# A change to a kernel

A Trainium2 kernel in raw Bass for eight cores. Each change is traced through the code before it is run; then its result is given, and at the end why.

## The inputs

From the reference program:

~~~python
kernel_name = 'mk_recurrent_d1_jaxref_2048_cb9241'
def setup_inputs(seed: int = 0):
    np.random.seed(seed)
    _w = jnp.asarray
    def _L0_attn_setup():
        import jax, jax.numpy as jnp
        import numpy as np
        B, L, DM, H, N = (4, 4096, 2048, 32, 128)
        HD = DM // H
        key = jax.random.key(seed)
        ks = jax.random.split(key, 6)
        x = jax.random.normal(ks[0], (B, L, DM), dtype=jnp.float32)
        Wx = jax.random.normal(ks[1], (DM, 2 * N + H), dtype=jnp.float32) * 0.02
        Wg = jax.random.normal(ks[2], (DM, DM), dtype=jnp.float32) * 0.02
        bg = jnp.zeros((DM,), dtype=jnp.float32)
        Wo = jax.random.normal(ks[3], (DM, DM), dtype=jnp.float32) * 0.02
        A = -1.0 + 0.1 * jax.random.normal(ks[4], (H, N), dtype=jnp.float32)
        Dp = jnp.ones((H,), dtype=jnp.float32)
        return {'x': x, 'Wx': Wx, 'Wg': Wg, 'bg': bg, 'Wo': Wo, 'A': A, 'Dp': Dp}
    _L0_attn_in = _L0_attn_setup()
    def _L0_ffn_setup():
        import jax, jax.numpy as jnp
        import numpy as np
        DIM = 2048
        INNER = 8192
        EPS_RMS = 1e-06
        EPS_Q = 1e-05
        def simple_rms_norm(x, dim):
            rms = jnp.sqrt(jnp.mean(x * x, axis=-1, keepdims=True) + EPS_RMS)
            return x / rms * dim ** (-0.5)
        def activation_quant(x):
            scale = 127.0 / jnp.clip(jnp.max(jnp.abs(x), axis=-1, keepdims=True), EPS_Q)
            return jnp.clip(jnp.round(x * scale), -128, 127) / scale
        def weight_quant(w):
            return jnp.sign(w) * jnp.mean(jnp.abs(w))
        def bit_linear(x, w, b, dim_in):
            x_norm = simple_rms_norm(x, dim_in)
            x_q = activation_quant(x_norm)
            w_q = weight_quant(w)
            return jnp.einsum('bsd,od->bso', x_q, w_q) + b
        key = jax.random.key(seed)
        k1, k2, k3, k4, k5 = jax.random.split(key, 5)
        bound1 = 1.0 / np.sqrt(DIM)
        bound2 = 1.0 / np.sqrt(INNER)
        return {'x': jax.random.normal(k1, (4, 2048, DIM), dtype=jnp.float32), 'w1': jax.random.uniform(k2, (INNER, DIM), jnp.float32, -bound1, bound1), 'b1': jax.random.uniform(k3, (INNER,), jnp.float32, -bound1, bound1), 'w2': jax.random.uniform(k4, (DIM, INNER), jnp.float32, -bound2, bound2), 'b2': jax.random.uniform(k5, (DIM,), jnp.float32, -bound2, bound2)}
    _L0_ffn_in = _L0_ffn_setup()
    _d = {
        "L0_attn_x": _L0_attn_in["x"],
        "L0_attn_Wx": _L0_attn_in["Wx"],
        "L0_attn_Wg": _L0_attn_in["Wg"],
        "L0_attn_bg": _L0_attn_in["bg"],
        "L0_attn_Wo": _L0_attn_in["Wo"],
        "L0_attn_A": _L0_attn_in["A"],
        "L0_attn_Dp": _L0_attn_in["Dp"],
        "L0_ffn_w1": _L0_ffn_in["w1"],
        "L0_ffn_b1": _L0_ffn_in["b1"],
        "L0_ffn_w2": _L0_ffn_in["w2"],
        "L0_ffn_b2": _L0_ffn_in["b2"],
    }
    _x0 = _d["L0_attn_x"]
    _d["L0_attn_x"] = jax.random.normal(jax.random.fold_in(jax.random.key(seed), 1), (4, 2048, 2048), dtype=_x0.dtype)
    del _x0
    return _d
~~~

## The kernel

This version passes the check below. Parts that the changes do not touch are left out, as marked.

~~~python
import numpy as np
import ml_dtypes
from contextlib import ExitStack
import concourse.bass as bass
import concourse.mybir as mybir
from concourse.bass_utils import run_bass_kernel_spmd
F32 = mybir.dt.float32
BF16 = mybir.dt.bfloat16
I32 = mybir.dt.int32
AF = mybir.ActivationFunctionType
ALU = mybir.AluOpType
AX = mybir.AxisListType
B_, T, D = 4, 2048, 2048
H, N, HD = 32, 128, 64
INNER = 8192
TOWN = 1024
NCORES = 8
SQD = float(np.sqrt(D))
MAGIC = 12582912.0
def build_program():
    nc = bass.Bass("TRN2", target_bir_lowering=False)
    def dram(name, shape, dt, kind="ExternalInput"):
        return nc.dram_tensor(name, shape, dt, kind=kind).ap()
# ... lines 24 to 33 left out
    w2_hbm = dram("w2blk", [64, 128, 2048], F32)
# ... lines 35 to 39 left out
    out_hbm = dram("out", [TOWN, D], F32, "ExternalOutput")
# ... lines 41 to 43 left out
    al2_hbm = dram("al2sc", [1, 128], F32, "Internal")
    EARLY = [[], [(0, 0), (0, 1)], [(0, 2)], [(0, 3), (1, 0)], [(0, 4), (1, 1), (1, 2)],
             [(0, 5), (1, 3), (1, 4)], [(0, 6), (1, 5), (1, 6)], [(0, 7), (1, 7)]]
    GROUPS = [g for tile in EARLY for g in tile] + [(ib, t) for ib in range(2, 16) for t in range(8)]
    BLOCK_END = [max(n for n, g in enumerate(GROUPS) if g[0] == ib) + 1 for ib in range(16)]
    def early_groups(L):
        first = sum(len(g) for g in EARLY[:L])
        return range(first, first + len(EARLY[L]))
    def other_tile(n):
        return 8 + (n - 16) // 2 if 16 <= n < 32 and n % 2 == 0 else None
    def proj_step(n):
        return n - 33 if 33 <= n < 37 else None
    def unit_of(n):
        return n - 38 if 38 <= n < 38 + 64 else None
    def gate_of(n):
        return n - 107 if 107 <= n < 123 else None
    ORDER2 = []
# ... lines 61 to 64 left out
    SIGNS2 = [sum(s for _, s, _ in ORDER2[:i + 1]) for i in range(len(ORDER2))]
    SUMS2 = [sum(a for _, _, a in ORDER2[:i + 1]) for i in range(len(ORDER2))]
    PLACE2 = {q: i for i, (q, sign, _) in enumerate(ORDER2) if sign}
    LAST_SUM = max(i for i in range(len(ORDER2)) if ORDER2[i][2])
    def sums_upto(q):
        return [i for i in range(PLACE2[q] + 1) if ORDER2[i][2]]
    def f2_tile_end(db, t):
        return 8 * (16 * db + 15) + t + 1 if db < 3 else 8 * 60 + 4 * (t + 1)
    with ExitStack() as ctx:
        base = nc.sbuf_base
        base = (base + 31) // 32 * 32
        def sb(name, at, cols, dt):
            return nc.alloc_sbuf_tensor_at(name, [128, cols], dt, offset=base + at)
        KB = 1024
# ... lines 79 to 87 left out
        alphas = sb("alphas", 1760, 96, F32)
        aw1 = sb("aw1", 2176, 128, F32)
# ... lines 90 to 107 left out
        Cfm = sb("Cfm", 174 * KB, TOWN, F32)
# ... lines 109 to 111 left out
        d_t = [sb(f"d{i}", (134 + 4 * i) * KB, TOWN, F32) for i in range(6)]
# ... lines 113 to 117 left out
        yfB = sb("yfB", 158 * KB, 16 * TOWN, BF16)
# ... lines 119 to 121 left out
        sev = [sb("sev0", 138 * KB, 512, F32), sb("sev1", 140 * KB, 512, F32), sb("sev2", 4 * KB, 512, F32)]
# ... lines 123 to 126 left out
        w2f = [sb(f"w2f{i}", (70 + 8 * i) * KB, 2048, F32) for i in range(3)]
        sg2 = [sb(f"sg2_{i}", (94 + 4 * i) * KB, 2048, BF16) for i in range(6)]
        b2B = sb("b2B_t", 118 * KB, D, F32)
        al2B = sb("al2B", 3584, 128, F32)
        zb8 = [sb(f"zb{i}", (126 + 2 * i) * KB, 512, F32) for i in range(8)]
        zb = zb8[:4]
# ... lines 133 to 136 left out
        pm = ctx.enter_context(nc.psum_tensor("pm", [128, 4096], F32))
        pmb = pm.bitcast(BF16)
        def S(name):
            return ctx.enter_context(nc.semaphore(name))
# ... lines 141 to 154 left out
        eB_set, e_set, hi_set, lo_set, C_set = S("eB_set"), S("e_set"), S("hi_set"), S("lo_set"), S("C_set")
        pu_done, dm_done, ln_done, ex_done, dd_done = S("pu_done"), S("dm_done"), S("ln_done"), S("ex_done"), S("dd_done")
        sc_done, yp_done, py_done = S("sc_done"), S("yp_done"), S("py_done")
# ... lines 158 to 165 left out
        wo_in = [S(f"wo_in{i}") for i in range(2)]
        wo_done, sev_done = S("wo_done"), S("sev_done")
        s_out = [S(f"s_out{i}") for i in range(3)]
        w2_in = [S(f"w2_in{i}") for i in range(3)]
        sgn2, abs2, f2_done = S("sgn2"), S("abs2"), S("f2_done")
        ev2_dve, ev2_act = S("ev2_dve"), S("ev2_act")
        S2_out = [S(f"S2_out{i}") for i in range(8)]
        al2_v, al2_out, al2_in = S("al2_dve"), S("al2_out"), S("al2_in")
        b2_in = S("b2_in")
        z_in = [S(f"z_in{i}") for i in range(4)]
# ... lines 176 to 178 left out
        fz_done, si_done, ms_done, ax_done = S("fz_done"), S("si_done"), S("ms_done"), S("ax_done")
        o_out = [S(f"o_out{i}") for i in range(4)]
        block = ctx.enter_context(nc.Block())
        def bank(b):
            return pm[:, b * 512:(b + 1) * 512]
        def bank_bf(b):
            return pmb[:, b * 1024:(b + 1) * 1024]
        def s_place(v):
            return sin[v % 2] if v < 24 else sin8[v - 24]
        def x_place(v):
            return xin[v % 2] if v < 24 else xin8[v - 24] if v < 28 else (sin + xin)[v - 28]
        def s_ready(v):
            return (s_in[v % 2], 16 * (v // 2 + 1)) if v < 24 else (s8_in[v - 24], 16)
        def x_ready(v):
            return (xf_in[v % 2], 16 * (v // 2 + 1)) if v < 24 else (x8_in[v - 24], 16)
        def wo_of(t):
            return range((0, 10, 18, 25, 32)[min(t, 4)], (10, 18, 25, 32, 32)[min(t, 4)])
        def by_chunks(dst, i, half):
            return dst.rearrange("p (k t) -> p k t", k=16)[:, 8 * half:8 * half + 8, i * 128:(i + 1) * 128]
        def src_bank(b):
            return bank_bf(b).rearrange("p (k t) -> p k t", k=8)
        @block.sync
        def _(e):
# ... lines 202 to 225 left out
            e.wait_ge(z_done, 32)
            def final_loads(v):
                db, t = v // 8, v % 8
                if v == 0:
                    for i in range(8):
                        e.wait_ge(S2_out[i], 16 * 3)
                if db < 3:
                    if v >= 4:
                        e.wait_ge(o_out[v % 4], 16 * (v // 4))
                    e.dma_start(out=zb[v % 4][:], in_=S2_hbm[v]).then_inc(z_in[v % 4], 16)
                    if v >= 2:
                        e.wait_ge(ms_done, v - 1)
                elif v == 24:
                    e.wait_ge(sgn2, 64)
                e.dma_start(out=s_place(v)[:], in_=s_hbm[v]).then_inc(s_ready(v)[0], 16)
                if 2 <= v < 24:
                    e.wait_ge(ax_done, v - 1)
                if v == 28:
                    e.wait_ge(ax_done, 24)
                e.dma_start(out=x_place(v)[:],
                            in_=x_hbm[TOWN + t * 128:TOWN + (t + 1) * 128, db * 512:(db + 1) * 512]
                            ).then_inc(x_ready(v)[0], 16)
            vs = list(range(24))
            for i, (q, sign, summed) in enumerate(ORDER2):
                if i >= 3:
                    e.wait_ge(sgn2, SIGNS2[i - 3])
                    e.wait_ge(abs2, SUMS2[i - 3])
                e.dma_start(out=w2f[i % 3][:], in_=w2_hbm[q]).then_inc(w2_in[i % 3], 16)
                if i == 8:
                    e.wait_ge(q2_done, 64)
                    for j in range(3):
                        e.wait_ge(s_out[j], 16 * (11, 11, 10)[j])
                    e.dma_start(out=b2B[:], in_=b2B_hbm).then_inc(b2_in, 16)
                if i == LAST_SUM + 2:
                    e.wait_ge(al2_v, 1)
                    e.dma_start(out=al2_hbm.rearrange("o p -> p o"), in_=alphas[:, 81:82]).then_inc(al2_out, 16)
                    e.wait_ge(al2_out, 16)
                    e.dma_start(out=al2B[:], in_=al2_hbm.broadcast_to([128, 128])).then_inc(al2_in, 16)
                if sign and q >= 53:
                    for v in vs[2 * (q - 53):2 * (q - 53) + 2]:
                        final_loads(v)
            for v in range(22, 32):
                final_loads(v)
            for b in range(4):
                e.wait_ge(o_out[b], 16 * 8)
        @block.scalar
        def _(e):
# ... lines 273 to 275 left out
            def sign1(q):
                ib = q // 4
                if q % 4 == 0 and ib >= 2:
                    e.wait_ge(f1_done, BLOCK_END[ib - 2])
                e.wait_ge(w1_in[q % 3], 16 * (q // 3 + 1))
                e.activation(out=sl[ib % 2][:, (q % 4) * 2048:(q % 4 + 1) * 2048], in_=w1f[q % 3][:],
                             func=AF.Sign).then_inc(sgn1, 1)
            def store1(n):
                ib, t = GROUPS[n]
                e.wait_ge((ev1_dve, ev1_act)[n % 2], n // 2 + 1)
                e.dma_start(out=S1_hbm[t, ib], in_=ev1[n % 4][:]).then_inc(s1_out[n % 4], 16)
            def evict1(n):
                if n % 2:
                    e.wait_ge(f1_done, n + 1)
                    if n >= 4:
                        e.wait_ge(s1_out[n % 4], 16 * (n // 4))
                    e.activation(out=ev1[n % 4][:], in_=bank(n % 4), func=AF.Copy).then_inc(ev1_act, 1)
                    store1(n - 1)
                    store1(n)
            def own_sums(L):
                o = 24 * (L % 2)
                e.wait_ge(x_in[L % 2], 16 * (L // 2 + 1))
                if L >= 2:
                    e.wait_ge(tr_done, 2 * (L - 1))
                    e.wait_ge(nb_done, L - 1)
                e.activation(out=xnb[L % 2][:], in_=xt[L % 2][:], func=AF.Identity,
                             accum_out=ls[:, o:o + 1]).then_inc(ln_a, 1)
                e.wait_ge(ln_a, 2 * L + 1)
                e.activation(out=xnb[L % 2][:], in_=xt[L % 2][:], func=AF.Square,
                             accum_out=ls[:, o + 1:o + 2]).then_inc(ln_a, 1)
            def normed(L):
                o = 24 * (L % 2)
                e.wait_ge(nb_done, L + 1)
                if L >= 8:
                    e.wait_ge(tr_done, 2 * (L - 1))
                else:
                    e.wait_ge(ln_a, 2 * L + 2)
                e.activation(out=xnb[L % 2][:], in_=xt[L % 2][:], func=AF.Identity, scale=ls[:, o + 10:o + 11],
                             bias=ls[:, o + 12:o + 13]).then_inc(xn_done, 1)
            def evict_xn(L):
                e.wait_ge(tr_done, 2 * L + 1)
                e.activation(out=by_chunks(xnT_ow if L < 8 else xnT_ot, L % 8, 0), in_=src_bank(4),
                             func=AF.Copy).then_inc(evx_a, 1)
            own_sums(0)
            for L in range(8):
# ... lines 321 to 330 left out
                for half in range(2):
                    e.wait_ge(trk_done, 2 * L + half + 1)
                    e.activation(out=by_chunks(k1T, L, half), in_=src_bank(6 + half), func=AF.Copy).then_inc(evk, 1)
            for n in early_groups(7):
                evict1(n)
            for j in range(4):
                sign1(8 + j)
            def project(p):
# ... lines 339 to 341 left out
                if p == 0:
                    e.wait_ge(xn_done, 16)
                e.activation(out=eB[:, c0:c0 + 512], in_=bank(6), func=AF.Exp).then_inc(eB_set, 1)
                e.wait_ge(pE_done, p + 1)
                if p >= 1:
                    e.wait_ge(lo_set, p)
                if idx < 2:
                    e.activation(out=etmp[:64], in_=bank(7)[:64], func=AF.Exp, bias=maskc[:64, 0:1]).then_inc(e_set, 1)
                else:
                    e.activation(out=etmp[:64], in_=bank(7)[:64], func=AF.Exp).then_inc(e_set, 1)
            def unit(r):
                h, d, a = r // 2, d_t[r % 6], a_t[r % 3]
                e.wait_ge(dm_done, r + 1)
                e.activation(out=d[:], in_=d[:], func=AF.Ln, bias=1.0).then_inc(ln_done, 1)
                e.wait_ge(ln_done, r + 1)
                if r >= 3:
                    e.wait_ge(sc_done, r - 2)
                e.activation(out=a[:], in_=d[:], func=AF.Exp, scale=At[:, h:h + 1]).then_inc(ex_done, 1)
                e.wait_ge(ex_done, r + 1)
                e.activation(out=d[:], in_=d[:], func=AF.Square).then_inc(dd_done, 1)
            for n in range(16, 128):
                L, p, r, c = other_tile(n), proj_step(n), unit_of(n), gate_of(n)
# ... lines 364 to 375 left out
                if c is not None:
                    e.wait_ge(pg_done, c + 1)
                    if c >= 1:
                        e.wait_ge(yf_done, c)
                    e.activation(out=gt[:], in_=pm[:, 3072:4096], func=AF.Sigmoid, bias=bgc[:, c:c + 1]).then_inc(gt_done, 1)
                if n % 2 == 0 and n // 8 < 15:
                    sign1(4 * (n // 8 + 1) + (n % 8) // 2)
                evict1(n)
            def wo_evict(u):
                e.wait_ge(wo_done, u + 1)
                if u >= 3:
                    e.wait_ge(s_out[u % 3], 16 * (u // 3))
                e.activation(out=sev[u % 3][:], in_=bank(u % 4), func=AF.Copy).then_inc(sev_done, 1)
                e.wait_ge(sev_done, u + 1)
                e.dma_start(out=s_hbm[u], in_=sev[u % 3][:]).then_inc(s_out[u % 3], 16)
            for t in range(8):
                us = list(wo_of(t))
                for c in range(4):
                    n = 4 * t + c
                    rc = row[:, c * 2048:(c + 1) * 2048]
                    e.wait_ge(z_done, n + 1)
                    e.activation(out=rc, in_=rc, func=AF.Gelu).then_inc(ge_done, 1)
                for c in range(4):
                    n = 4 * t + c
# ... lines 400 to 406 left out
                    if c == 0 and t == 1:
                        for i in range(4):
                            e.wait_ge(s1_out[i], 16 * 32)
                    if c == 0 and t == 4:
                        e.wait_ge(wo_done, 32)
                    e.activation(out=k2T[t][:, 0:2048], in_=row[:, c * 2048:(c + 1) * 2048], func=AF.Square,
                                 accum_out=hs[:, c:c + 1]).then_inc(sq2_done, 1)
                    for u in us[3 * c:3 * c + 3]:
                        wo_evict(u)
                if t == 7:
                    for q in range(2):
                        e.wait_ge(w2_in[q], 16)
                        e.activation(out=sg2[q][:], in_=w2f[q][:], func=AF.Sign).then_inc(sgn2, 1)
                for p in range(8):
                    n = 8 * t + p
                    e.wait_ge(tp_done, n + 1)
                    e.activation(out=k2T[t][:, p * 1024:(p + 1) * 1024], in_=bank_bf(4 + n % 2), func=AF.Copy).then_inc(tev_done, 1)
            def store_out(v):
                e.wait_ge(ax_done, v + 1)
                e.dma_start(out=out_hbm[(v % 8) * 128:(v % 8 + 1) * 128, (v // 8) * 512:(v // 8 + 1) * 512],
                            in_=zb[v % 4][:]).then_inc(o_out[v % 4], 16)
            def silu(v):
                e.wait_ge(fz_done, v + 1)
                e.activation(out=zb[v % 4][:], in_=zb[v % 4][:], func=AF.Silu).then_inc(si_done, 1)
            for db in range(4):
                for q in range(16 * db + 5, min(64, 16 * db + 21)) if db else range(2, 21):
                    i = PLACE2[q]
                    e.wait_ge(w2_in[i % 3], 16 * (i // 3 + 1))
                    if q < 6:
                        e.wait_ge(q2_done, 64)
                    else:
                        e.wait_ge(f2_done, 8 * (q - 5))
                    e.activation(out=sg2[q % 6][:], in_=w2f[i % 3][:], func=AF.Sign).then_inc(sgn2, 1)
                    if q >= 54:
                        for v in (2 * (q - 54), 2 * (q - 54) + 1):
                            silu(v)
                            if v >= 2:
                                store_out(v - 2)
                if db < 3:
                    for t in range(1, 8, 2):
                        v = 8 * db + t
# ... lines 448 to 450 left out
                        else:
                            for i in range(2):
                                e.wait_ge(s_out[i], 16 * 11)
                        e.activation(out=zb8[v % 8][:], in_=bank(t), func=AF.Copy).then_inc(ev2_act, 1)
            for v in range(20, 32):
                silu(v)
                store_out(v - 2)
            for v in range(30, 32):
                store_out(v)
        @block.vector
        def _(e):
            ns = 0
            e.memset(onesf[:], 1.0).then_inc(ones_set, 1)
            def abs_sum1(q):
                e.wait_ge(w1_in[q % 3], 16 * (q // 3 + 1))
                e.reduce_sum(out=aw1[:, q:q + 1], in_=w1f[q % 3][:], axis=AX.X, apply_absolute_value=True).then_inc(abs1, 1)
            def evict1(n):
                if n % 2 == 0:
                    e.wait_ge(f1_done, n + 1)
                    if n >= 4:
                        e.wait_ge(s1_out[n % 4], 16 * (n // 4))
                    e.tensor_copy(ev1[n % 4][:], bank(n % 4)).then_inc(ev1_dve, 1)
            def evict_xn(L):
                e.wait_ge(tr_done, 2 * L + 2)
                e.tensor_copy(by_chunks(xnT_ow if L < 8 else xnT_ot, L % 8, 1), src_bank(5)).then_inc(evx_d, 1)
            def extremes(L):
                o = 24 * (L % 2)
                e.wait_ge(x_in[L % 2], 16 * (L // 2 + 1))
                e.reduce_max(out=ls[:, o + 2:o + 3], in_=xt[L % 2][:], axis=AX.X).then_inc(mm_done, 1)
                e.tensor_reduce(out=ls[:, o + 3:o + 4], in_=xt[L % 2][:], axis=AX.X, op=ALU.min).then_inc(mm_done, 1)
            extremes(0)
            for L in range(8):
                o = 24 * (L % 2)
                def c_(i, w=1):
                    return ls[:, o + i:o + i + w]
# ... lines 486 to 560 left out
            def other_bias(L):
                o = 24 * (L % 2)
                e.wait_ge(pw_done, L + 1)
                e.scalar_tensor_tensor(out=ls[:, o + 12:o + 13], in0=ls[:, o + 4:o + 5], scalar=-1.0,
                                       in1=ls[:, o + 10:o + 11], op0=ALU.mult, op1=ALU.mult).then_inc(nb_done, 1)
            def project(p):
                idx = (2, 3, 0, 1)[p]
                c0 = idx * 512
                e.wait_ge(e_set, p + 1)
                e.tensor_copy(ehl[:64, c0:c0 + 512], etmp[:64]).then_inc(hi_set, 1)
                e.wait_ge(hi_set, p + 1)
                e.tensor_sub(ehl[32:64, c0:c0 + 512], etmp[32:64], ehl[32:64, c0:c0 + 512]).then_inc(lo_set, 1)
                if idx >= 2:
                    e.wait_ge(pC_done, p + 1)
                    e.tensor_copy(Cfm[:, p * 512:(p + 1) * 512], bank(6)).then_inc(C_set, 1)
            def product(r):
                if r == 0:
                    e.wait_ge(eB_set, 4)
                    e.wait_ge(pE_done, 4)
                if r >= 6:
                    if r % 2:
                        e.wait_ge(py_done, (r - 5) // 2)
                    else:
                        e.wait_ge(sc_done, r - 4)
                half = r % 2
                e.wait_ge(pu_done, r + 1)
                e.tensor_mul(d_t[r % 6][:], eB[:, half * TOWN:(half + 1) * TOWN], pm[:, 2048:3072]).then_inc(dm_done, 1)
            def scan(r):
                d = d_t[r % 6]
                e.wait_ge(ex_done, r + 1)
                e.wait_ge(dd_done, r + 1)
                if r % 2:
                    e.wait_ge(sc_done, r)
                e.tensor_tensor_scan(out=d[:], data0=a_t[r % 3][:], data1=d[:],
                                     initial=d_t[(r - 1) % 6][:, TOWN - 1:TOWN] if r % 2 else 0.0,
                                     op0=ALU.mult, op1=ALU.add).then_inc(sc_done, 1)
            for n in range(16, 128):
                L, p, r, c = other_tile(n), proj_step(n), unit_of(n), gate_of(n)
                if n == 16:
                    e.wait_ge(const_in, 16 * 6)
# ... lines 601 to 610 left out
                    product(r)
                if 38 + 2 <= n < 38 + 66:
                    scan(n - 40)
                if n == 106:
                    e.wait_ge(py_done, 32)
                    e.tensor_copy(yhl[:64], pm[:64, 3072:4096]).then_inc(yhi_set, 1)
                    e.wait_ge(yhi_set, 1)
                    e.tensor_sub(yhl[32:64], pm[32:64, 3072:4096], yhl[32:64]).then_inc(ylo_set, 1)
                if c is not None:
# ... lines 620 to 625 left out
                    e.wait_ge(gt_done, c + 1)
                    e.tensor_mul(yfB[:, c * TOWN:(c + 1) * TOWN], sf[:], gt[:]).then_inc(yf_done, 1)
                if n % 2 == 0 and n // 8 < 15:
                    abs_sum1(4 * (n // 8 + 1) + (n % 8) // 2)
                evict1(n)
                if n == 120:
                    e.wait_ge(abs1, 64)
                    e.reduce_sum(out=alphas[:, 82:83], in_=aw1[:, 0:64], axis=AX.X).then_inc(al_v, 1)
            e.wait_ge(al_p, 1)
            e.tensor_scalar(out=a1col[:, 0:8], in0=qsm[:, 64:72], scalar1=bank(4)[:, 0:1],
# ... lines 636 to 638 left out
            for t in range(8):
# ... lines 640 to 648 left out
                e.wait_ge(mx_done, 4 * t + 4)
                e.reduce_max(out=hs[:, 8:9], in_=hs[:, 4:8], axis=AX.X).then_inc(hst, 1)
                e.wait_ge(sq2_done, 4 * t + 4)
                e.reduce_sum(out=hs[:, 9:10], in_=hs[:, 0:4], axis=AX.X).then_inc(hst, 1)
                e.wait_ge(hst, 6 * t + 2)
                e.tensor_scalar(out=hs[:, 11:12], in0=hs[:, 9:10], scalar1=1.0, scalar2=1e-6 * INNER,
# ... lines 655 to 676 left out
            for db in range(3):
                for i in sums_upto(16 * db + 20)[done:]:
                    q = ORDER2[i][0]
                    e.wait_ge(w2_in[i % 3], 16 * (i // 3 + 1))
                    e.reduce_sum(out=aw1[:, 64 + q:65 + q], in_=w2f[i % 3][:], axis=AX.X,
                                 apply_absolute_value=True).then_inc(abs2, 1)
                    done += 1
                for t in range(0, 8, 2):
                    v = 8 * db + t
                    e.wait_ge(f2_done, f2_tile_end(db, t))
                    if v >= 8:
                        e.wait_ge(S2_out[v % 8], 16 * (v // 8))
                    else:
                        for i in range(2):
                            e.wait_ge(s_out[i], 16 * 11)
                    e.tensor_copy(zb8[v % 8][:], bank(t)).then_inc(ev2_dve, 1)
            e.wait_ge(abs2, 64)
            e.reduce_sum(out=alphas[:, 81:82], in_=aw1[:, 64:128], axis=AX.X).then_inc(al2_v, 1)
            e.wait_ge(al2_in, 16)
            e.reduce_sum(out=alphas[:, 83:84], in_=al2B[:], axis=AX.X).then_inc(al2_v, 1)
            e.wait_ge(al2_v, 2)
            e.tensor_scalar(out=a1col[:, 16:24], in0=a1col[:, 8:16], scalar1=alphas[:, 83:84],
                            scalar2=1.0 / (127.0 * INNER * D), op0=ALU.mult, op1=ALU.mult).then_inc(al2_v, 1)
            e.wait_ge(al2_v, 3)
            e.wait_ge(b2_in, 16)
            def times_s(v):
                e.wait_ge(si_done, v + 1)
                e.wait_ge(*s_ready(v))
                e.tensor_mul(zb[v % 4][:], zb[v % 4][:], s_place(v)[:]).then_inc(ms_done, 1)
            for v in range(32):
                db, t = v // 8, v % 8
                if db < 3:
                    e.wait_ge(z_in[v % 4], 16 * (v // 4 + 1))
                    src = zb[v % 4][:]
                else:
                    e.wait_ge(f2_done, f2_tile_end(3, t))
                    e.wait_ge(o_out[v % 4], 16 * (v // 4))
                    src = bank(t)
                e.scalar_tensor_tensor(out=zb[v % 4][:], in0=src, scalar=a1col[:, 16 + t:17 + t],
                                       in1=b2B[:, db * 512:(db + 1) * 512], op0=ALU.mult, op1=ALU.add).then_inc(fz_done, 1)
                if v >= 1:
                    times_s(v - 1)
            times_s(31)
        @block.tensor
        def _(e):
            def group1(n):
                ib, t = GROUPS[n]
                if n >= 4:
                    e.wait_ge((ev1_dve, ev1_act)[n % 2], n // 2 - 1)
                if ib < 2:
                    e.wait_ge(evk, 2 * (t + 1))
                for k in range(16):
                    if k % 4 == 0 and (n < 16 or t == 0):
                        e.wait_ge(sgn1, 4 * ib + k // 4 + 1)
                    m = e.matmul(bank(n % 4), k1T[:, k * TOWN + t * 128:k * TOWN + (t + 1) * 128],
                                 sl[ib % 2][:, k * 512:(k + 1) * 512], start=(k == 0), stop=(k == 15))
                m.then_inc(f1_done, 1)
            def turn(L):
                e.wait_ge(xn_done, L + 1)
                for half in range(2):
                    if L >= 1:
                        e.wait_ge((evx_a, evx_d)[half], L)
                    for k in range(8 * half, 8 * half + 8):
                        m = e.transpose(bank_bf(4 + half)[:, (k % 8) * 128:(k % 8 + 1) * 128],
                                        xnb[L % 2][:, k * 128:(k + 1) * 128], eyeb[:])
                    m.then_inc(tr_done, 1)
# ... lines 743 to 755 left out
            def project(p):
# ... lines 757 to 764 left out
                else:
                    e.wait_ge(C_set, min(p, 2))
                    e.wait_ge(eB_set, p)
                    e.wait_ge(e_set, p)
# ... lines 769 to 778 left out
            def spread(r):
                h, half = r // 2, r % 2
                if r == 0:
                    e.wait_ge(lo_set, 4)
                    e.wait_ge(sel_in, 32)
                else:
                    e.wait_ge(dm_done, r)
                for tc in range(2):
                    m = e.matmul(bank(4 + tc), bsel[:64, h * 128:(h + 1) * 128],
                                 ehl[:64, half * TOWN + tc * 512:half * TOWN + (tc + 1) * 512], start=True, stop=True)
                m.then_inc(pu_done, 1)
            def y_sum(h):
                if h == 0:
                    e.wait_ge(eB_set, 4)
                    e.wait_ge(e_set, 4)
                e.wait_ge(yp_done, h + 1)
                for tc in range(2):
                    m = e.matmul(bank(6 + tc)[:64], onehot[:, 31 - h:95 - h],
                                 d_t[(2 * h + 1) % 6][:, tc * 512:(tc + 1) * 512], start=(h == 0), stop=(h == H - 1))
                m.then_inc(py_done, 1)
# ... lines 799 to 817 left out
            for n in range(16, 128):
# ... lines 819 to 830 left out
                if n == 125:
                    e.wait_ge(sf_done, 16)
                    e.wait_ge(al_v, 1)
                    e.wait_ge(ones_set, 1)
                    e.matmul(bank(4)[:, 0:1], onesf[:], alphas[:, 82:83], start=True, stop=True).then_inc(al_p, 1)
            def wo_group(u):
                db, t = u // 8, u % 8
# ... lines 838 to 841 left out
                    e.wait_ge(yf_done, 16)
                if t == 0:
                    e.wait_ge(wo_in[db % 2], 16 * (db // 2 + 1))
                if u >= 4:
                    e.wait_ge(sev_done, u - 3)
                for k in range(16):
                    m = e.matmul(bank(u % 4), yfB[:, k * TOWN + t * 128:k * TOWN + (t + 1) * 128],
                                 WoB[db % 2][:, k * 512:(k + 1) * 512], start=(k == 0), stop=(k == 15))
                m.then_inc(wo_done, 1)
            for t in range(8):
# ... lines 852 to 863 left out
            def group2(q, t):
                db, g = q // 16, q % 16
                if q == 0:
                    e.wait_ge(tev_done, 64)
                    e.wait_ge(sev_done, 32)
                elif g == 0:
                    e.wait_ge((ev2_dve, ev2_act)[t % 2], 4 * (db - 1) + t // 2 + 1)
                for c in range(4):
                    ic = 4 * g + c
                    m = e.matmul(bank(t), k2T[t][:, ic * 128:(ic + 1) * 128], sg2[q % 6][:, c * 512:(c + 1) * 512],
                                 start=(ic == 0), stop=(ic == 63))
                m.then_inc(f2_done, 1)
            for q in range(60):
                e.wait_ge(sgn2, q + 1)
                for t in range(8):
                    group2(q, t)
            e.wait_ge(sgn2, 64)
            for t in range(8):
                for q in range(60, 64):
                    group2(q, t)
        @block.gpsimd
        def _(e):
            def x_load(L):
                r0 = TOWN + L * 128 if L < 8 else (L - 8) * 128
                e.dma_start(out=xt[L % 2][:], in_=x_hbm[r0:r0 + 128, :]).then_inc(x_in[L % 2], 16)
# ... lines 889 to 914 left out
            def wg_load(c):
                e.dma_start(out=WgB[c % 3][:], in_=Wg_hbm[c]).then_inc(wg_in[c % 3], 16)
            e.wait_ge(pE_done, 4)
            wg_load(0)
            for h in range(H):
                e.wait_ge(sc_done, 2 * h + 2)
                if h == 0:
                    e.wait_ge(C_set, 2)
                d = d_t[(2 * h + 1) % 6]
                e.tensor_mul(d[:], d[:], Cfm[:]).then_inc(yp_done, 1)
            wg_load(1)
            wg_load(2)
            def wo_load(db):
                if db >= 2:
                    e.wait_ge(wo_done, 8 * (db - 1))
                e.dma_start(out=WoB[db % 2].rearrange("p (k c) -> p k c", k=16),
                            in_=Wo_hbm[:, db * 512:(db + 1) * 512].rearrange("(k p) c -> p k c", p=128)
                            ).then_inc(wo_in[db % 2], 16)
# ... lines 933 to 946 left out
                e.tensor_tensor(out=hs[:, 10:11], in0=hs[:, 11:12], in1=pexp[:, 0:1], op=ALU.pow).then_inc(pw2_done, 1)
                if t == 0:
                    wo_load(3)
            for db in range(3):
                for t in range(8):
                    v = 8 * db + t
                    e.wait_ge((ev2_dve, ev2_act)[t % 2], 4 * db + t // 2 + 1)
                    e.dma_start(out=S2_hbm[v], in_=zb8[v % 8][:]).then_inc(S2_out[v % 8], 16)
            for v in range(32):
                e.wait_ge(ms_done, v + 1)
                e.wait_ge(*x_ready(v))
                e.tensor_add(zb[v % 4][:], zb[v % 4][:], x_place(v)[:]).then_inc(ax_done, 1)
    return nc
def host_inputs(full):
    x = np.asarray(full["L0_attn_x"], np.float32)
    Wx = np.asarray(full["L0_attn_Wx"], np.float32)
    WxP = np.concatenate([Wx[:, :N], Wx[:, 2 * N:], Wx[:, 2 * N:], Wx[:, N:2 * N]], axis=1)
    WxP = np.ascontiguousarray(WxP.reshape(16, 128, 320).transpose(1, 0, 2)).reshape(128, 16 * 320)
    Wg = np.asarray(full["L0_attn_Wg"], np.float32)
    Wgb = np.ascontiguousarray(Wg.reshape(16, 128, 16, 128).transpose(2, 1, 0, 3)).reshape(16, 128, 2048)
    bg = np.asarray(full["L0_attn_bg"], np.float32)
    Wo = np.ascontiguousarray(np.asarray(full["L0_attn_Wo"], np.float32))
    A = np.asarray(full["L0_attn_A"], np.float32)
    Dp = np.asarray(full["L0_attn_Dp"], np.float32)
    w1 = np.asarray(full["L0_ffn_w1"], np.float32)
    b1 = np.asarray(full["L0_ffn_b1"], np.float32)
    w2 = np.asarray(full["L0_ffn_w2"], np.float32)
    b2 = np.asarray(full["L0_ffn_b2"], np.float32)
    At = np.ascontiguousarray(A.T)
    Dpc = np.ascontiguousarray(np.repeat(Dp, HD).reshape(16, 128).T)
    bgc = np.ascontiguousarray(bg.reshape(16, 128).T)
    w1blk = np.ascontiguousarray(w1.reshape(16, 512, 4, 4, 128).transpose(0, 2, 4, 3, 1)).reshape(64, 128, 2048)
    w2blk = np.ascontiguousarray(w2.reshape(4, 512, 16, 4, 128).transpose(0, 2, 4, 3, 1)).reshape(64, 128, 2048)
    b1B = np.ascontiguousarray(np.broadcast_to(b1, (128, INNER)))
    b2B = np.ascontiguousarray(np.broadcast_to(b2, (128, D)))
    onehot = np.zeros((128, 95), np.float32)
    onehot[:, 31] = 1
    onehot[:, 63] = 1
    selst = np.zeros((64, 16, 128), ml_dtypes.bfloat16)
    for c in range(16):
        for p in range(128):
            h = (c * 128 + p) // HD
            selst[h, c, p] = 1
            selst[32 + h, c, p] = 1
    bsel = np.zeros((64, H, 128), ml_dtypes.bfloat16)
    for h in range(H):
        bsel[h, h, :] = 1
        bsel[32 + h, h, :] = 1
    eyeb = np.eye(128).astype(ml_dtypes.bfloat16)
    shared = dict(Wx=WxP, Wg=Wgb, bgc=bgc, Wo=Wo, At=At, Dpc=Dpc, w1blk=w1blk, b1B=b1B, w2blk=w2blk, b2B=b2B,
                  onehot=onehot, selst=selst.reshape(64, 16 * 128), bsel=bsel.reshape(64, H * 128), eyeb=eyeb)
    in_maps = []
    for c in range(NCORES):
        b, gg = c // 2, c % 2
        if gg == 1:
            xs = np.ascontiguousarray(x[b])
        else:
            xs = np.ascontiguousarray(
                np.concatenate([np.zeros((TOWN, D), np.float32), x[b, :TOWN]], axis=0))
        m = dict(shared)
        m["x_sh"] = xs
        m["maskc"] = np.full((64, 1), 0.0 if gg == 1 else -40.0, np.float32)
        in_maps.append(m)
    return in_maps
def assemble(results):
    out = np.empty((B_, T, D), np.float32)
    for c in range(NCORES):
        b, gg = c // 2, c % 2
        out[b, gg * TOWN:(gg + 1) * TOWN, :] = results[c]["out"]
    return out
def kernel(**inputs):
    in_maps = host_inputs(inputs)
    nc = build_program()
    res = run_bass_kernel_spmd(nc, in_maps, core_ids=list(range(NCORES)))
    return assemble(res.results)
~~~

## The check

Each version is built for the chip and then run in the instruction-level simulator with its race detector on. The run must end, and the outputs must be finite and agree with the reference within bounds. A version can fail by a data race, a semaphore race, a deadlock, NaN or inf, wrong values, a read of memory that it has not written, or a refusal by the build. The simulator fills memory that was never written with NaN and refuses most reads of bytes that still belong to an earlier tile.

## Change 1, to the kernel above

~~~diff
--- before.py
+++ after.py
@@ -166,7 +166,7 @@
         wo_in = [S(f"wo_in{i}") for i in range(2)]
         wo_done, sev_done = S("wo_done"), S("sev_done")
         s_out = [S(f"s_out{i}") for i in range(3)]
-        w2_in = [S(f"w2_in{i}") for i in range(3)]
+        w2_in, w2p_in = [S(f"w2_in{i}") for i in range(3)], [S(f"w2p_in{i}") for i in range(3)]
         sgn2, abs2, f2_done = S("sgn2"), S("abs2"), S("f2_done")
         ev2_dve, ev2_act = S("ev2_dve"), S("ev2_act")
         S2_out = [S(f"S2_out{i}") for i in range(8)]
@@ -183,6 +183,11 @@
             return pm[:, b * 512:(b + 1) * 512]
         def bank_bf(b):
             return pmb[:, b * 1024:(b + 1) * 1024]
+        def w2_ready(i):
+            first = PLACE2[48]
+            if i < first:
+                return w2_in[i % 3], 16 * (i // 3 + 1)
+            return w2p_in[i % 3], 16 * ((i - first) // 3 + 1)
         def s_place(v):
             return sin[v % 2] if v < 24 else sin8[v - 24]
         def x_place(v):
@@ -193,6 +198,8 @@
             return (xf_in[v % 2], 16 * (v // 2 + 1)) if v < 24 else (x8_in[v - 24], 16)
         def wo_of(t):
             return range((0, 10, 18, 25, 32)[min(t, 4)], (10, 18, 25, 32, 32)[min(t, 4)])
+        def wo_bank(u):
+            return bank((0, 1, 2, 3, 6, 7)[u % 6])
         def by_chunks(dst, i, half):
             return dst.rearrange("p (k t) -> p k t", k=16)[:, 8 * half:8 * half + 8, i * 128:(i + 1) * 128]
         def src_bank(b):
@@ -245,27 +252,26 @@
                 e.dma_start(out=x_place(v)[:],
                             in_=x_hbm[TOWN + t * 128:TOWN + (t + 1) * 128, db * 512:(db + 1) * 512]
                             ).then_inc(x_ready(v)[0], 16)
-            vs = list(range(24))
-            for i, (q, sign, summed) in enumerate(ORDER2):
+            def store_out(v):
+                e.wait_ge(ax_done, v + 1)
+                e.dma_start(out=out_hbm[(v % 8) * 128:(v % 8 + 1) * 128, (v // 8) * 512:(v // 8 + 1) * 512],
+                            in_=zb[v % 4][:]).then_inc(o_out[v % 4], 16)
+            for i in range(PLACE2[48]):
                 if i >= 3:
                     e.wait_ge(sgn2, SIGNS2[i - 3])
                     e.wait_ge(abs2, SUMS2[i - 3])
-                e.dma_start(out=w2f[i % 3][:], in_=w2_hbm[q]).then_inc(w2_in[i % 3], 16)
+                e.dma_start(out=w2f[i % 3][:], in_=w2_hbm[ORDER2[i][0]]).then_inc(w2_in[i % 3], 16)
                 if i == 8:
                     e.wait_ge(q2_done, 64)
                     for j in range(3):
                         e.wait_ge(s_out[j], 16 * (11, 11, 10)[j])
                     e.dma_start(out=b2B[:], in_=b2B_hbm).then_inc(b2_in, 16)
-                if i == LAST_SUM + 2:
-                    e.wait_ge(al2_v, 1)
-                    e.dma_start(out=al2_hbm.rearrange("o p -> p o"), in_=alphas[:, 81:82]).then_inc(al2_out, 16)
-                    e.wait_ge(al2_out, 16)
-                    e.dma_start(out=al2B[:], in_=al2_hbm.broadcast_to([128, 128])).then_inc(al2_in, 16)
-                if sign and q >= 53:
-                    for v in vs[2 * (q - 53):2 * (q - 53) + 2]:
-                        final_loads(v)
-            for v in range(22, 32):
+            for v in range(32):
                 final_loads(v)
+                if v >= 2:
+                    store_out(v - 2)
+            for v in range(30, 32):
+                store_out(v)
             for b in range(4):
                 e.wait_ge(o_out[b], 16 * 8)
         @block.scalar
@@ -385,7 +391,7 @@
                 e.wait_ge(wo_done, u + 1)
                 if u >= 3:
                     e.wait_ge(s_out[u % 3], 16 * (u // 3))
-                e.activation(out=sev[u % 3][:], in_=bank(u % 4), func=AF.Copy).then_inc(sev_done, 1)
+                e.activation(out=sev[u % 3][:], in_=wo_bank(u), func=AF.Copy).then_inc(sev_done, 1)
                 e.wait_ge(sev_done, u + 1)
                 e.dma_start(out=s_hbm[u], in_=sev[u % 3][:]).then_inc(s_out[u % 3], 16)
             for t in range(8):
@@ -411,37 +417,31 @@
                         e.wait_ge(wo_done, 32)
                     e.activation(out=k2T[t][:, 0:2048], in_=row[:, c * 2048:(c + 1) * 2048], func=AF.Square,
                                  accum_out=hs[:, c:c + 1]).then_inc(sq2_done, 1)
-                    for u in us[3 * c:3 * c + 3]:
-                        wo_evict(u)
                 if t == 7:
                     for q in range(2):
                         e.wait_ge(w2_in[q], 16)
                         e.activation(out=sg2[q][:], in_=w2f[q][:], func=AF.Sign).then_inc(sgn2, 1)
+                for u in us:
+                    wo_evict(u)
                 for p in range(8):
                     n = 8 * t + p
                     e.wait_ge(tp_done, n + 1)
                     e.activation(out=k2T[t][:, p * 1024:(p + 1) * 1024], in_=bank_bf(4 + n % 2), func=AF.Copy).then_inc(tev_done, 1)
-            def store_out(v):
-                e.wait_ge(ax_done, v + 1)
-                e.dma_start(out=out_hbm[(v % 8) * 128:(v % 8 + 1) * 128, (v // 8) * 512:(v // 8 + 1) * 512],
-                            in_=zb[v % 4][:]).then_inc(o_out[v % 4], 16)
             def silu(v):
                 e.wait_ge(fz_done, v + 1)
                 e.activation(out=zb[v % 4][:], in_=zb[v % 4][:], func=AF.Silu).then_inc(si_done, 1)
             for db in range(4):
                 for q in range(16 * db + 5, min(64, 16 * db + 21)) if db else range(2, 21):
                     i = PLACE2[q]
-                    e.wait_ge(w2_in[i % 3], 16 * (i // 3 + 1))
+                    e.wait_ge(*w2_ready(i))
                     if q < 6:
                         e.wait_ge(q2_done, 64)
                     else:
                         e.wait_ge(f2_done, 8 * (q - 5))
                     e.activation(out=sg2[q % 6][:], in_=w2f[i % 3][:], func=AF.Sign).then_inc(sgn2, 1)
-                    if q >= 54:
-                        for v in (2 * (q - 54), 2 * (q - 54) + 1):
+                    if q >= 50 and q < 62:
+                        for v in (2 * (q - 50), 2 * (q - 50) + 1):
                             silu(v)
-                            if v >= 2:
-                                store_out(v - 2)
                 if db < 3:
                     for t in range(1, 8, 2):
                         v = 8 * db + t
@@ -452,11 +452,8 @@
                             for i in range(2):
                                 e.wait_ge(s_out[i], 16 * 11)
                         e.activation(out=zb8[v % 8][:], in_=bank(t), func=AF.Copy).then_inc(ev2_act, 1)
-            for v in range(20, 32):
+            for v in range(24, 32):
                 silu(v)
-                store_out(v - 2)
-            for v in range(30, 32):
-                store_out(v)
         @block.vector
         def _(e):
             ns = 0
@@ -594,6 +591,12 @@
                 e.tensor_tensor_scan(out=d[:], data0=a_t[r % 3][:], data1=d[:],
                                      initial=d_t[(r - 1) % 6][:, TOWN - 1:TOWN] if r % 2 else 0.0,
                                      op0=ALU.mult, op1=ALU.add).then_inc(sc_done, 1)
+            def weigh(h):
+                e.wait_ge(sc_done, 2 * h + 2)
+                if h == 0:
+                    e.wait_ge(C_set, 2)
+                d = d_t[(2 * h + 1) % 6]
+                e.tensor_mul(d[:], d[:], Cfm[:]).then_inc(yp_done, 1)
             for n in range(16, 128):
                 L, p, r, c = other_tile(n), proj_step(n), unit_of(n), gate_of(n)
                 if n == 16:
@@ -611,6 +614,10 @@
                     product(r)
                 if 38 + 2 <= n < 38 + 66:
                     scan(n - 40)
+                    if n % 2 == 0 and n >= 42:
+                        weigh((n - 42) // 2)
+                if n == 104:
+                    weigh(31)
                 if n == 106:
                     e.wait_ge(py_done, 32)
                     e.tensor_copy(yhl[:64], pm[:64, 3072:4096]).then_inc(yhi_set, 1)
@@ -677,10 +684,13 @@
             for db in range(3):
                 for i in sums_upto(16 * db + 20)[done:]:
                     q = ORDER2[i][0]
-                    e.wait_ge(w2_in[i % 3], 16 * (i // 3 + 1))
+                    e.wait_ge(*w2_ready(i))
                     e.reduce_sum(out=aw1[:, 64 + q:65 + q], in_=w2f[i % 3][:], axis=AX.X,
                                  apply_absolute_value=True).then_inc(abs2, 1)
                     done += 1
+                if db == 2:
+                    e.wait_ge(abs2, 64)
+                    e.reduce_sum(out=alphas[:, 81:82], in_=aw1[:, 64:128], axis=AX.X).then_inc(al2_v, 1)
                 for t in range(0, 8, 2):
                     v = 8 * db + t
                     e.wait_ge(f2_done, f2_tile_end(db, t))
@@ -690,8 +700,6 @@
                         for i in range(2):
                             e.wait_ge(s_out[i], 16 * 11)
                     e.tensor_copy(zb8[v % 8][:], bank(t)).then_inc(ev2_dve, 1)
-            e.wait_ge(abs2, 64)
-            e.reduce_sum(out=alphas[:, 81:82], in_=aw1[:, 64:128], axis=AX.X).then_inc(al2_v, 1)
             e.wait_ge(al2_in, 16)
             e.reduce_sum(out=alphas[:, 83:84], in_=al2B[:], axis=AX.X).then_inc(al2_v, 1)
             e.wait_ge(al2_v, 2)
@@ -703,6 +711,10 @@
                 e.wait_ge(si_done, v + 1)
                 e.wait_ge(*s_ready(v))
                 e.tensor_mul(zb[v % 4][:], zb[v % 4][:], s_place(v)[:]).then_inc(ms_done, 1)
+            def plus_x(v):
+                e.wait_ge(ms_done, v + 1)
+                e.wait_ge(*x_ready(v))
+                e.tensor_add(zb[v % 4][:], zb[v % 4][:], x_place(v)[:]).then_inc(ax_done, 1)
             for v in range(32):
                 db, t = v // 8, v % 8
                 if db < 3:
@@ -716,7 +728,11 @@
                                        in1=b2B[:, db * 512:(db + 1) * 512], op0=ALU.mult, op1=ALU.add).then_inc(fz_done, 1)
                 if v >= 1:
                     times_s(v - 1)
+                if v >= 2:
+                    plus_x(v - 2)
             times_s(31)
+            plus_x(30)
+            plus_x(31)
         @block.tensor
         def _(e):
             def group1(n):
@@ -842,10 +858,10 @@
                     e.wait_ge(yf_done, 16)
                 if t == 0:
                     e.wait_ge(wo_in[db % 2], 16 * (db // 2 + 1))
-                if u >= 4:
-                    e.wait_ge(sev_done, u - 3)
+                if u >= 6:
+                    e.wait_ge(sev_done, u - 5)
                 for k in range(16):
-                    m = e.matmul(bank(u % 4), yfB[:, k * TOWN + t * 128:k * TOWN + (t + 1) * 128],
+                    m = e.matmul(wo_bank(u), yfB[:, k * TOWN + t * 128:k * TOWN + (t + 1) * 128],
                                  WoB[db % 2][:, k * 512:(k + 1) * 512], start=(k == 0), stop=(k == 15))
                 m.then_inc(wo_done, 1)
             for t in range(8):
@@ -916,12 +932,7 @@
                 e.dma_start(out=WgB[c % 3][:], in_=Wg_hbm[c]).then_inc(wg_in[c % 3], 16)
             e.wait_ge(pE_done, 4)
             wg_load(0)
-            for h in range(H):
-                e.wait_ge(sc_done, 2 * h + 2)
-                if h == 0:
-                    e.wait_ge(C_set, 2)
-                d = d_t[(2 * h + 1) % 6]
-                e.tensor_mul(d[:], d[:], Cfm[:]).then_inc(yp_done, 1)
+            e.wait_ge(yp_done, 32)
             wg_load(1)
             wg_load(2)
             def wo_load(db):
@@ -947,15 +958,28 @@
                 e.tensor_tensor(out=hs[:, 10:11], in0=hs[:, 11:12], in1=pexp[:, 0:1], op=ALU.pow).then_inc(pw2_done, 1)
                 if t == 0:
                     wo_load(3)
-            for db in range(3):
+            def spill(db):
                 for t in range(8):
                     v = 8 * db + t
                     e.wait_ge((ev2_dve, ev2_act)[t % 2], 4 * db + t // 2 + 1)
                     e.dma_start(out=S2_hbm[v], in_=zb8[v % 8][:]).then_inc(S2_out[v % 8], 16)
-            for v in range(32):
-                e.wait_ge(ms_done, v + 1)
-                e.wait_ge(*x_ready(v))
-                e.tensor_add(zb[v % 4][:], zb[v % 4][:], x_place(v)[:]).then_inc(ax_done, 1)
+            def w2_load(i):
+                e.wait_ge(sgn2, SIGNS2[i - 3])
+                e.wait_ge(abs2, SUMS2[i - 3])
+                e.dma_start(out=w2f[i % 3][:], in_=w2_hbm[ORDER2[i][0]]).then_inc(w2p_in[i % 3], 16)
+            spill(0)
+            spill(1)
+            for q in range(48, 51):
+                w2_load(PLACE2[q])
+            e.wait_ge(al2_v, 1)
+            e.dma_start(out=al2_hbm.rearrange("o p -> p o"), in_=alphas[:, 81:82]).then_inc(al2_out, 16)
+            e.wait_ge(al2_out, 16)
+            e.dma_start(out=al2B[:], in_=al2_hbm.broadcast_to([128, 128])).then_inc(al2_in, 16)
+            for q in range(51, 53):
+                w2_load(PLACE2[q])
+            spill(2)
+            for q in range(53, 64):
+                w2_load(PLACE2[q])
     return nc
 def host_inputs(full):
     x = np.asarray(full["L0_attn_x"], np.float32)
~~~

### Trace

1. The diff, in order.
- New semaphores `w2p_in[0..2]`; `w2_ready(i)` picks `w2_in` below `PLACE2[48]`, else `w2p_in`.
- `wo_bank(u)`: banks 0,1,2,3,6,7 by u % 6.
- sync: w2 loads stop before `PLACE2[48]`, the al2 exchange leaves, then `final_loads(0..31)` run with `store_out(v-2)`.
- scalar: `wo_evict` reads `wo_bank` and moves after the squares; `store_out` goes; sign waits use `w2_ready`; `silu` moves to q = 50..61, tail 24..31.
- vector: `weigh(h)` and `plus_x(v)` arrive; the first al2 sum moves before the db = 2 evictions.
- tensor: `wo_group` uses `wo_bank` and `sev_done, u - 5`.
- gpsimd: the Cfm products go, replaced by `wait_ge(yp_done, 32)`; `spill`, `w2_load` and the al2 exchange arrive; the x adds go.

2. Banks 6 and 7 in the Wo phase. Does a group write them while a gate reads them? The gate sigmoid reads `pm[:, 3072:4096]`, banks 6 and 7, and DVE's `yf_done` increment follows its wait on `gt_done`. `wo_group` has `e.wait_ge(yf_done, 16)` under a condition left out (lines 838 to 841). If it is u = 0, groups 4 and 5 come after it on PE. Reuse: u = 6 returns to bank 0 and waits `sev_done` 1, the eviction of u = 0; u = 31 waits 26, the eviction of u = 25, same residue. `group2` at q = 0 waits `sev_done` 32. Transposes use banks 4 and 5 only. The printed part agrees with itself.

3. Does moving `wo_evict` after the four squares stall anything? At t = 0, groups 0..5 run free and group 6 needs `sev_done` 1, which now follows the squares. The squares need gelu, which needs `z_done`. At t = 4 the square waits `wo_done` 32; all 32 evictions belong to t = 0..3, and group 31 needs `sev_done` 26. No cycle in the printed lines.

4. `weigh` on DVE. n = 42: `scan(2)` then `weigh(0)`, which waits `sc_done` 2 (scans 0 and 1 at n = 40, 41) and `C_set` 2, set by DVE's project at n = 33 and 34. Middle, n = 72: `weigh(15)` waits 32, scans through 32 being issued. Last: n = 102 gives `weigh(30)`, n = 104 gives `weigh(31)`, before the `py_done` 32 wait at n = 106. Product 7 at n = 45 wants `py_done` 1, and `weigh(0)` precedes it. Every operand is SBUF fp32, legal on VectorE. The call site of `y_sum` on PE is left out, so whether PE waits for `yp_done` ahead of a spread that DVE needs cannot be settled here.

5. gpsimd's `wait_ge(yp_done, 32)` before `wg_load(1)` is stronger than the removed waits: it implies `sc_done` 64 and `C_set` 2.

6. The w2 stream. `first = PLACE2[48]`; gpsimd loads places of q = 48..63. The counts of `w2p_in` need those places to be consecutive; lines 61 to 64 are left out. DVE takes every sum by `sums_upto(52)` and then waits `abs2` 64, so all 64 sums lie at or before the place of q = 52. Whether they all lie before q = 51 is also in the missing lines. Splitting the semaphore keeps sync's increments apart from gpsimd's, and a load waits on the signs and sums three places back before it overwrites `w2f`.

7. The al2 exchange. gpsimd waits `al2_v` 1, now produced before DVE's db = 2 evictions, then sends `al2B`; DVE waits `al2_in` 16 after those evictions. Its `al2_v` values stay 1, 2, 3 in order.

8. `silu` on ACT. The loop for db = 2 is `range(16 * db + 5, min(64, 16 * db + 21))`, that is q = 37..52. The new test `if q >= 50 and q < 62` holds at q = 50, 51 and 52, inside db = 2. So `silu(0)` is issued after sign 50 and before ACT's db = 2 evictions of tiles t = 1, 3, 5, 7. The old threshold, 54, lay in db = 3, after those evictions. Can `fz_done` reach 1 that early?

9. `silu(0)` waits `fz_done` 1. DVE's first `scalar_tensor_tensor` increments it, but for v = 0 it first does `e.wait_ge(z_in[0], 16)`. Only sync's `final_loads(0)` increments `z_in[0]`, and its v = 0 branch says `for i in range(8): e.wait_ge(S2_out[i], 16 * 3)` before any load. That branch is unchanged.

10. `S2_out[i]` gains 16 per spill: `spill(0)` gives 16, `spill(1)` 32, and only `spill(2)` brings 48. `spill(2)` at t = 1 (v = 17) waits `ev2_act` at 4*2 + 0 + 1 = 9. ACT has given four increments in db = 0 and four in db = 1, so the count is 8. The ninth is the activation on bank 1 in `if db < 3`, after the whole q loop of db = 2.

11. Does something else free the chain? ACT runs its stream in order, so it cannot reach the eviction past the wait at q = 50. DVE increments only `ev2_dve`, never `ev2_act`. No other DMA increments `S2_out` or `z_in`. The loop is closed: ACT `silu(0)` → DVE `fz_done` → sync `z_in[0]` → gpsimd `S2_out[1]` → ACT `ev2_act` 9. gpsimd is also held before `spill(2)`: `w2_load` of q = 53 comes later, but that of q = 52 waits for the sign of q = 49 or so, already issued, so gpsimd does reach the spill and stops at t = 1.

12. The output side, briefly. `store_out(v-2)` on sync follows `final_loads(v)`, whose `o_out` wait at v concerns v - 4, already stored. `plus_x(v-2)` follows `times_s(v-1)` on DVE and waits `ms_done`. These agree among themselves but are not reached.

13. Weighing: steps 4 and 6 leave open only points in unprinted lines. Steps 8 to 11 give a cycle independent of timing, made wholly of printed waits, and no wrong data precedes it in those lines. The forecast is a hang: ACT stands at `fz_done` 1 after the sign of q = 50, with DVE, sync and gpsimd waiting behind it.

Verdict before the run: it deadlocks (chance of passing: 2 in 100).

### Result

The version deadlocked.

~~~text
DeadlockException: Deadlock detected!
simulate(): machine quiescent with 5 timeline(s) still parked — deadlock:
  Core 0: SP waits for PL, PL waits for ACT, ACT waits for DVE, DVE waits for SP.
  Core 0: SP is stuck at I-621 (EventSemaphore, just after kernel.py:263): S2_out1 (Sem196) is 32 and must be >= 48. PL I-12451 (DMACopy, kernel.py:965) would add 16, but comes 1 instruction after I-12450, where PL is stuck.
  Core 0: PL is stuck at I-12450 (EventSemaphore, just before kernel.py:965): ev2_act (Sem194) is 8 and must be >= 9. ACT I-2771 (Activation, kernel.py:454) would add 1, but comes 20 instructions after I-2751, where ACT is stuck; 3 more instructions would add to it.
  Core 0: ACT is stuck at I-2751 (EventSemaphore, just before kernel.py:432): fz_done (Sem231) is 0 and must be >= 1. DVE I-4817 (TensorScalarPtr, kernel.py:727) would add 1, but comes 1 instruction after I-4816, where DVE is stuck; 31 more instructions would add to it.
  Core 0: DVE is stuck at I-4816 (EventSemaphore, just before kernel.py:727): z_in0 (Sem207) is 0 and must be >= 16. SP I-628 (DMACopy, kernel.py:242) would add 16, but comes 7 instructions after I-621, where SP is stuck; 5 more instructions would add to it.
  Core 0: PE is stuck at I-11711 (EventSemaphore, just before kernel.py:889): ev2_act (Sem194) is 8 and must be >= 9. ACT I-2771 (Activation, kernel.py:454) would add 1, but comes 20 instructions after I-2751, where ACT is stuck; 3 more instructions would add to it.
~~~

## Trying a fix

Steps 8 to 11 found this fault: ACT parks on `fz_done` 1 in `silu(0)` while `ev2_act` is 8, hence `S2_out1` stays 32 and `z_in0` 0. PE wants the same ninth eviction. A repair must place every `silu` after the db = 2 evictions, so from q = 53.

~~~diff
--- before.py
+++ after.py
@@ -440,6 +440,6 @@
                         e.wait_ge(f2_done, 8 * (q - 5))
                     e.activation(out=sg2[q % 6][:], in_=w2f[i % 3][:], func=AF.Sign).then_inc(sgn2, 1)
-                    if q >= 50 and q < 62:
-                        for v in (2 * (q - 50), 2 * (q - 50) + 1):
+                    if q >= 53:
+                        for v in (2 * (q - 53), 2 * (q - 53) + 1):
                             silu(v)
                 if db < 3:
@@ -453,5 +453,5 @@
                                 e.wait_ge(s_out[i], 16 * 11)
                         e.activation(out=zb8[v % 8][:], in_=bank(t), func=AF.Copy).then_inc(ev2_act, 1)
-            for v in range(24, 32):
+            for v in range(22, 32):
                 silu(v)
         @block.vector
~~~

The signs 53 to 63 carry `silu(0)` to `silu(21)`, and the tail takes 22 to 31, so each runs once. ACT gives `ev2_act` 12 first, which frees `spill(2)` and `final_loads(0)`. The wait for `sgn2` 64 at v = 24 needs no silu after 21. The open risk is a race or an overlap that the hang hid, in the moved loads or in banks 6 and 7, whose guard rests on left-out lines. Chance of passing: 85 in 100.

The patched version passed the check.

The hang and the pass together bear out that `silu(0)` has to follow the db = 2 evictions; the patched version was not run on a chip. It cures the fault. It gives up silus beside the signs of q = 50 to 52, and the tail gains v = 22 and 23. The cause's "so from q = 53" holds only while the evictions stay behind the q loop: moving them ahead of the sign of q = 50 would be another place to mend, which was not run.

## Why change 1 failed

The deciding rule comes from the code: the first Silu needs all three spills, so it must follow ACT's db = 2 evictions on the same in-order engine. The original kernel was protected by `if q >= 54`, which holds in db = 3 alone.

A chip would likely hang too (not run): the cycle is made of semaphore waits, and the Trainium skill states that ScalarE's queue is strict FIFO.

The trace in hindsight. The forecast was right. Steps 8 to 11 decided it. Step 9 is false in "Only sync's `final_loads(0)` increments `z_in[0]`": v = 0, 4, 8, 12, 16 and 20 all do, six loads; all sit behind the same SP wait, so the cycle stands. Step 11 repeats the slip in "No other DMA increments `S2_out` or `z_in`". Its "the sign of q = 49 or so" was a guess about `ORDER2`; gpsimd parked inside `spill(2)` shows that it did get past the loads for q = 51 and 52 and the al2 exchange. The opening of the sentence with that guess, "gpsimd is also held before `spill(2)`", is therefore false, as its own end says. Step 13's list of waiting engines leaves out PE, which the message also shows parked. Steps 2, 3, 4 and 6 rested partly on left-out lines; the patched version, which keeps those changes, passed, and that settles their doubts in the simulator.

To carry over. When work is moved earlier in one engine's in-order loop, follow its wait back through the other engines and check that no increment the chain needs is issued later on that same engine, here the db = 2 evictions after the q loop.
